# A change to a kernel

A Trainium2 kernel in Tile for eight cores. Each change is traced through the code before it is run; then its result is given, and at the end why.

## The inputs

The reference program's inputs, by name, type and shape, before any split over the cores:

~~~text
L0_attn_x: bfloat16 [4, 1024, 128]
L0_attn_ln_g: bfloat16 [128]
L0_attn_ln_b: bfloat16 [128]
L0_attn_Wq: bfloat16 [128, 128]
L0_attn_bq: bfloat16 [128]
L0_attn_Wk: bfloat16 [128, 128]
L0_attn_bk: bfloat16 [128]
L0_attn_Wv: bfloat16 [128, 128]
L0_attn_bv: bfloat16 [128]
L0_ffn_g_shared: bfloat16 [128]
L0_ffn_W1_s: bfloat16 [2, 128, 512]
L0_ffn_b1_s: bfloat16 [2, 512]
L0_ffn_W2_s: bfloat16 [2, 512, 128]
L0_ffn_b2_s: bfloat16 [2, 128]
L0_ffn_g_routed: bfloat16 [128]
L0_ffn_W1_r: bfloat16 [8, 128, 512]
L0_ffn_b1_r: bfloat16 [8, 512]
L0_ffn_W2_r: bfloat16 [8, 512, 128]
L0_ffn_b2_r: bfloat16 [8, 128]
L0_ffn_centroids: bfloat16 [128, 8]
~~~

## The kernel

This version passes the check below.

~~~python
import concourse.bass as bass
from concourse import mybir
from concourse.masks import make_identity
F32 = mybir.dt.float32
FR = mybir.dt.float32r
BF16 = mybir.dt.bfloat16
I32 = mybir.dt.int32
U32 = mybir.dt.uint32
ALU = mybir.AluOpType
AF = mybir.ActivationFunctionType
AX = mybir.AxisListType
G = 4
WARM = 10
EG = 6
SCALE = 1.0 / (8.0 ** 0.5)
L_LO, L_HI = 2.0 ** -60, 2.0 ** 100
EPS = 1e-5
RMS_EPS = 1.1920928955078125e-07
E_CONST = 2.718281828459045
def input_shard_spec():
    return {"L0_attn_x": (("core_a", "core_b"), None, None)}
def flat(ap):
    return ap.rearrange("p a b -> p (a b)")
def kernel(tc, ins, outs):
    nc = tc.nc
    with (
        tc.sbuf_pool(name="const", bufs=1) as cp,
        tc.sbuf_pool(name="work", bufs=1) as wp,
        tc.psum_pool(name="ps", bufs=1) as pp,
    ):
        with tc.manual_schedule():
            _body(tc, nc, ins, outs[0], cp, wp, pp)
def _body(tc, nc, ins, out, cp, wp, pp):
    x = ins["L0_attn_x"][0]
    pid = nc.partition_id()
    half = pid & 1
    DV, PO, AC, PE = nc.vector, nc.gpsimd, nc.scalar, nc.tensor
    x_sb = cp.tile([128, 8, 128], BF16, name="x_sb")
    xo_sb = cp.tile([128, 4, 128], BF16, name="xo_sb")
    wq_raw = cp.tile([128, 128], BF16, name="wq_raw")
    wk_raw = cp.tile([128, 128], BF16, name="wk_raw")
    wv = cp.tile([128, 128], BF16, name="wv")
    brow_raw = cp.tile([1, 2, 128], BF16, name="brow_raw")
    colb = cp.tile([128, 4], BF16, name="colb")
    g0b = cp.tile([128, 2], BF16, name="g0b")
    bv_bc = cp.tile([128, 128], BF16, name="bv_bc")
    w1 = cp.tile([128, 10, 512], BF16, name="w1")
    w1z = cp.tile([128, 10, 512], BF16, name="w1z")
    w1p = cp.tile([128, 10, 512], BF16, name="w1p")
    w2 = cp.tile([128, 10, 4, 128], BF16, name="w2")
    b2 = cp.tile([10, 128], BF16, name="b2")
    cent_b = cp.tile([128, 8], BF16, name="cent_b")
    xr = x.rearrange("(t p) d -> p t d", p=128)
    nc.sync.dma_start(out=x_sb[:, 0:4, :], in_=xr[:, 0:4, :])
    nc.scalar.dma_start(out=x_sb[:, 4:8, :], in_=xr[:, 4:8, :])
    AC.preload_act_table_set("natural_log_exp_and_others")
    sy = nc.sync.dma_start
    sy(out=wk_raw[:], in_=ins["L0_attn_Wk"][:, :])
    sy(out=wq_raw[:], in_=ins["L0_attn_Wq"][:, :])
    sy(out=colb[:, 0:1], in_=ins["L0_attn_ln_g"][:, None])
    sy(out=colb[:, 1:2], in_=ins["L0_attn_ln_b"][:, None])
    sy(out=brow_raw[:, 0, :], in_=ins["L0_attn_bq"][None, :])
    sy(out=brow_raw[:, 1, :], in_=ins["L0_attn_bk"][None, :])
    sy(out=wv[:], in_=ins["L0_attn_Wv"][:, :])
    sy(out=bv_bc[:], in_=ins["L0_attn_bv"][None, :].broadcast_to([128, 128]))
    sy(out=colb[:, 2:3], in_=ins["L0_ffn_g_shared"][:, None])
    sy(out=colb[:, 3:4], in_=ins["L0_ffn_g_routed"][:, None])
    sy(out=g0b[:, 0:1], in_=ins["L0_ffn_g_shared"][None, 0:1].broadcast_to([128, 1]))
    sy(out=g0b[:, 1:2], in_=ins["L0_ffn_g_routed"][None, 0:1].broadcast_to([128, 1]))
    for nm, lo, hi in (("s", 0, 2), ("r", 2, 10)):
        a = ins["L0_ffn_W1_" + nm]
        sy(out=w1[:, lo:hi, :], in_=a.rearrange("e c h -> c e h"))
        sy(out=w1z[:, lo:hi, :], in_=a.rearrange("e c h -> c e h")[0:1, :, :].broadcast_to([128, hi - lo, 512]))
    sy(
        out=xo_sb[:],
        in_=x[bass.ds(half * 512, 512), :].rearrange("(t p) d -> p t d", p=128),
    )
    sy(out=w2[:, 0:2, :, :], in_=ins["L0_ffn_W2_s"].rearrange("e (a p) c -> p e a c", p=128))
    sy(out=w2[:, 2:10, :, :], in_=ins["L0_ffn_W2_r"].rearrange("e (a p) c -> p e a c", p=128))
    sy(out=b2[0:8, :], in_=ins["L0_ffn_b2_r"][:, :])
    sy(out=b2[8:10, :], in_=ins["L0_ffn_b2_s"][:, :])
    sy(out=cent_b[:], in_=ins["L0_ffn_centroids"][:, :])
    idb = cp.tile([128, 128], BF16, name="idb")
    idf = cp.tile([128, 128], F32, name="idf")
    idr = cp.tile([128, 128], FR, name="idr")
    wqp = cp.tile([128, 16, 32], FR, name="wqp")
    wkp = cp.tile([128, 16, 32], FR, name="wkp")
    wvr = cp.tile([128, 128], FR, name="wvr")
    brow = cp.tile([1, 2, 16, 32], BF16, name="brow")
    ones = cp.tile([1, 2], BF16, name="ones")
    col = cp.tile([128, 4], F32, name="col")
    g0f = cp.tile([128, 2], F32, name="g0f")
    qkb = cp.tile([128, 2, 4], F32, name="qkb")
    vaug = cp.tile([128, 8, 16, 32], BF16, name="vaug")
    lall = cp.tile([128, 2, 4, 2, 4], F32, name="lall")
    iota8 = cp.tile([128, 2, 8], F32, name="iota8")
    iota8i = cp.tile([128, 2, 8], I32, name="iota8i")
    expc = cp.tile([128, 16], F32, name="expc")
    mhalf = cp.tile([128, 2], F32, name="mhalf")
    ones2 = cp.tile([128, 2], F32, name="ones2")
    qp = cp.tile([128, G, 512], FR, name="qp")
    kp = cp.tile([128, G, 1024], FR, name="kp")
    xnT = cp.tile([128, 1024], FR, name="xnT")
    y_tok = cp.tile([128, 4, 128], F32, name="y_tok")
    flag = cp.tile([1, 1], I32, name="flag")
    warm = cp.tile([128, 512], BF16, name="warm")
    DV.memset(warm[:], 0.0)
    DV.memset(ones[:], 1.0)
    DV.memset(brow[:], 0.0)
    DV.memset(brow[:, 1, :, 8:9], 1.0)
    make_identity(nc, idb[:])
    PO.memset(wkp[:].bitcast(F32), 0.0)
    PO.memset(wqp[:].bitcast(F32), 0.0)
    make_identity(nc, idf[:])
    PO.memset(vaug[:, :, :, 9:32], 0.0)
    PO.memset(vaug[:, :, :, 8:9], 1.0)
    PO.memset(expc[:], E_CONST)
    PO.memset(ones2[:], 1.0)
    PO.memset(mhalf[:], -0.5)
    PO.iota(iota8i[:], pattern=[[0, 2], [1, 8]], base=0, channel_multiplier=0)
    PO.tensor_copy(iota8[:], iota8i[:])
    z = wp.tile([128, 8, 128], FR, name="z")
    st1 = wp.tile([128, 8, 6], F32, name="st1")
    mv1 = wp.tile([128, 8, 2], F32, name="mv1")
    r1 = wp.tile([128, 8], F32, name="r1")
    nmr = wp.tile([128, 8], F32, name="nmr")
    def stats1(hh):
        sl = slice(4 * hh, 4 * hh + 4)
        for t in range(4 * hh, 4 * hh + 4):
            DV.bn_stats(st1[:, t, :], x_sb[:, t, :])
        for t in range(4 * hh, 4 * hh + 4):
            DV.bn_aggr(mv1[:, t, :], st1[:, t, :])
        DV.tensor_scalar(r1[:, sl], mv1[:, sl, 1], 1.0 + EPS, EPS * EPS, ALU.mult, ALU.add)
    def rstd1(hh):
        sl = slice(4 * hh, 4 * hh + 4)
        AC.activation(r1[:, sl], r1[:, sl], AF.Ln)
        AC.activation(r1[:, sl], r1[:, sl], AF.Exp, scale=-0.5)
    def z_act(t):
        AC.activation(z[:, t, :], x_sb[:, t, :], AF.Identity, scale=r1[:, t : t + 1], bias=nmr[:, t : t + 1])
    stats1(0)
    rstd1(0)
    for t in range(4, 8):
        DV.bn_stats(st1[:, t, :], x_sb[:, t, :])
    DV.scalar_tensor_tensor(nmr[:, 0:4], mv1[:, 0:4, 0], -1.0, r1[:, 0:4], ALU.mult, ALU.mult)
    z_act(0)
    for t in range(4, 8):
        DV.bn_aggr(mv1[:, t, :], st1[:, t, :])
    DV.tensor_scalar(r1[:, 4:8], mv1[:, 4:8, 1], 1.0 + EPS, EPS * EPS, ALU.mult, ALU.add)
    z_act(1)
    rstd1(1)
    z_act(2)
    DV.tensor_copy(idr[:], idb[:])
    DV.tensor_copy(wkp[:, :, 0:8], wk_raw[:].rearrange("p (h d) -> p h d", d=8))
    DV.tensor_copy(col[:, 0:2], colb[:, 0:2])
    for t in (3, 4, 5, 6, 7):
        DV.tensor_scalar(z[:, t, :], x_sb[:, t, :], mv1[:, t, 0:1], r1[:, t : t + 1], ALU.subtract, ALU.mult)
    for i in (1, 0):
        DV.tensor_copy(brow[:, i, :, 0:8], brow_raw[:, i, :].rearrange("p (h d) -> p h d", d=8))
    DV.tensor_copy(wqp[:, :, 0:8], wq_raw[:].rearrange("p (h d) -> p h d", d=8))
    def stile():
        return pp.tile([128, 2, 512], F32, name="s", tag="s", bufs=3)
    def mtile(dt=F32):
        return pp.tile([128, 512 * 4 // mybir.dt.size(dt)], dt, name="m", tag="m", bufs=1)
    def ytile():
        return pp.tile([128, 512], F32, name="y", tag="y", bufs=1)
    wps = stile()
    for _ in range(WARM):
        PE.matmul(wps[:, 0, :], lhsT=warm[:, 0:128], rhs=warm[:], start=True, stop=True)
    tx = stile()
    for t in range(8):
        PE.matmul(tx[:, t // 4, (t % 4) * 128 : (t % 4) * 128 + 128], lhsT=z[:, t, :], rhs=idr[:], start=True, stop=True)
    bq = mtile()
    for i in range(2):
        for g in range(G):
            c = 2 * (4 * i + g)
            PE.matmul(bq[:, c : c + 2], lhsT=flat(brow[:, i, 4 * g : 4 * g + 4, :]), rhs=ones[:], start=True, stop=True)
    AC.activation(xnT[:, 0:512], tx[:, 0, :], AF.Identity, scale=col[:, 0:1], bias=col[:, 1:2])
    DV.tensor_scalar(xnT[:, 512:1024], tx[:, 1, :], col[:, 0:1], col[:, 1:2], ALU.mult, ALU.add)
    DV.tensor_copy(
        qkb[:].rearrange("p i g -> p (i g)"), bq[:, 0:16].rearrange("p (k two) -> p k two", two=2)[:, :, 0]
    )
    def project(ps, g, i, lo, n, eng):
        wpad = (wqp, wkp)[i]
        dst = (qp, kp)[i][:, g, lo : lo + n]
        rhs = xnT[:, bass.ds(half * 512 + lo, n)] if i == 0 else xnT[:, lo : lo + n]
        PE.matmul(ps, lhsT=flat(wpad[:, 4 * g : 4 * g + 4, :]), rhs=rhs, start=True, stop=True)
        b = qkb[:, i, g : g + 1]
        if eng is AC:
            AC.activation(dst, ps, AF.Identity, bias=b)
        else:
            DV.tensor_scalar(dst, ps, b, None, ALU.add)
    def values(k):
        vp = mtile()
        for u in range(4):
            t = 4 * k + u
            PE.matmul(vp[:, u * 128 : u * 128 + 128], lhsT=xnT[:, t * 128 : t * 128 + 128], rhs=wvr[:], start=True, stop=True)
        for u in range(0, 4, 2):
            t = 4 * k + u
            DV.tensor_tensor(
                vaug[:, t : t + 2, :, 0:8],
                vp[:, u * 128 : u * 128 + 256].rearrange("p (u h d) -> p u h d", u=2, d=8),
                bv_bc[:].rearrange("p (h d) -> p h d", d=8).unsqueeze(1).broadcast_to([128, 2, 16, 8]),
                ALU.add,
            )
    quads = [(hf, g, k) for hf in range(2) for g in range(G) for k in range(4)]
    NQ = len(quads)
    ptile = {}
    yt = {}
    def scores(q):
        hf, g, k = quads[q]
        s = [stile(), stile()]
        for u in range(2):
            kt = 2 * k + u
            for j in range(4):
                PE.matmul(
                    s[j // 2][:, j % 2, u * 256 : u * 256 + 256],
                    lhsT=kp[32 * j : 32 * j + 32, g, kt * 128 : kt * 128 + 128],
                    rhs=qp[32 * j : 32 * j + 32, g, hf * 256 : hf * 256 + 256],
                    start=True,
                    stop=True,
                    tile_position=(32 * j, 0),
                )
        p = wp.tile([128, 4, 512], BF16, name="p", tag="p", bufs=4)
        for c in range(2):
            AC.activation(p[:, 2 * c : 2 * c + 2, :], s[c][:], AF.Exp, scale=SCALE)
        ptile[q] = p
    def av(q):
        hf, g, k = quads[q]
        if k == 0:
            yt[hf, g] = ytile()
        for u in range(2):
            kt = 2 * k + u
            for j in range(4):
                PE.matmul(
                    yt[hf, g][32 * j : 32 * j + 32, 0:256],
                    lhsT=vaug[:, kt, 4 * g + j, :],
                    rhs=ptile[q][:, j, u * 256 : u * 256 + 256],
                    start=(kt == 0),
                    stop=(kt == 7),
                    tile_position=(0, 32 * j),
                )
        if k == 3:
            finish_a(hf, g)
    def finish_a(hf, g):
        yT = wp.tile([128, 256], F32, name="yT", tag="yT", bufs=2)
        DV.tensor_copy(yT[:], yt[hf, g][:, 0:256])
        yt[hf, g] = yT
    def finish_b(hf, g):
        yT = yt[hf, g]
        tp = mtile()
        for t in range(2):
            PE.transpose(tp[:, t * 128 : t * 128 + 128], yT[:, t * 128 : t * 128 + 128], idf[:])
        tv = tp[:, 0:256].rearrange("p (t j r) -> p t j r", t=2, r=32)
        lv = lall[:, hf, g, :, :]
        rc = wp.tile([128, 2, 4], F32, name="rc", tag="rc", bufs=2)
        DV.reciprocal(rc[:], tv[:, :, :, 8])
        dst = y_tok[:, 2 * hf : 2 * hf + 2, 32 * g : 32 * g + 32]
        DV.tensor_tensor(
            dst.rearrange("p t (j d) -> p t j d", d=8),
            tv[:, :, :, 0:8],
            rc[:].unsqueeze(3).broadcast_to([128, 2, 4, 8]),
            ALU.mult,
        )
        DV.tensor_copy(lv, tv[:, :, :, 8])
        DV.tensor_tensor(dst, dst, xo_sb[:, 2 * hf : 2 * hf + 2, 32 * g : 32 * g + 32], ALU.add)
    vd = {}
    def verdict_a():
        lf = lall[:].rearrange("p a b c d -> p (a b c d)")
        m = wp.tile([128, 64], F32, name="gm")
        mn = wp.tile([128, 1], F32, name="gmn")
        DV.tensor_single_scalar(m[:], lf, L_LO, ALU.is_ge)
        DV.scalar_tensor_tensor(m[:], lf, L_HI, m[:], ALU.is_le, ALU.mult)
        DV.tensor_reduce(mn[:], m[:], AX.X, ALU.min)
        vd[0] = mn
    def verdict_b():
        mn = vd[0]
        tot = mtile()
        PE.matmul(tot[0:1, 0:2], lhsT=mn[:], rhs=ones2[:], start=True, stop=True)
        vd[0] = tot
    def verdict_c():
        tot = vd[0]
        DV.tensor_single_scalar(flag[:], tot[0:1, 0:1], 127.5, ALU.is_ge)
    g0w = [False]
    def fold(e):
        k = 0 if e < 2 else 1
        if not g0w[0]:
            g0w[0] = True
            DV.tensor_copy(col[:, 2:4], colb[:, 2:4])
            DV.tensor_copy(g0f[:], g0b[:])
        PO.tensor_scalar(w1z[:, e, :], w1z[:, e, :], g0f[:, k : k + 1], None, ALU.mult)
        DV.scalar_tensor_tensor(
            w1p[:, e, :], w1[:, e, :], col[:, 2 + k : 3 + k], w1z[:, e, :], ALU.mult, ALU.subtract
        )
        if e == 9:
            sy(out=w1p[0:1, 0:2, :], in_=ins["L0_ffn_b1_s"][None, :, :])
            sy(out=w1p[0:1, 2:10, :], in_=ins["L0_ffn_b1_r"][None, :, :])
    def row_max():
        mx = wp.tile([128, 4, 16], F32, name="mx")
        for t in range(4):
            for h in range(16):
                g, j = h // 4, h % 4
                s = stile()
                for c in range(2):
                    PE.matmul(
                        s[:, c, :],
                        lhsT=qp[32 * j : 32 * j + 32, g, t * 128 : t * 128 + 128],
                        rhs=kp[32 * j : 32 * j + 32, g, c * 512 : c * 512 + 512],
                        start=True, stop=True, tile_position=(32 * j, 0),
                    )
                DV.tensor_reduce(mx[:, t, h : h + 1], s[:, 0:2, :], AX.XY, ALU.max, negate=True)
        aug = wp.tile([128, 4, 16, 32], F32, name="aug")
        DV.memset(aug[:], 0.0)
        DV.tensor_copy(aug[:, :, :, 8], mx[:])
        for t in range(4):
            for g in range(G):
                a = mtile()
                PE.transpose(a[:, 0:128], flat(aug[:, t, 4 * g : 4 * g + 4, :]), idf[:])
                d = qp[:, g, t * 128 : t * 128 + 128]
                DV.tensor_tensor(d, d, a[:, 0:128], ALU.add)
    mv2 = wp.tile([128, 4, 2], F32, name="mv2")
    rr = wp.tile([128, 2, 2, 2], F32, name="rr")
    rrv = wp.tile([128, 2, 2, 2], F32, name="rrv")
    un = wp.tile([128, 4, 128], F32, name="un")
    uhT = wp.tile([128, 512], BF16, name="uhT")
    ulT = wp.tile([128, 512], BF16, name="ulT")
    u1T = wp.tile([128, 512], BF16, name="u1T")
    gt = wp.tile([128, 4, 8], F32, name="gt")
    gT = wp.tile([10, 512], BF16, name="gT")
    acc = wp.tile([128, 4, 128], F32, name="acc")
    ob = wp.tile([128, 4, 128], BF16, name="ob")
    hA = wp.tile([128, 10, 4, 256], BF16, name="hA")
    def ln2(hf):
        st = wp.tile([128, 2, 6], F32, name="st2", tag="st2", bufs=2)
        for t in range(2):
            DV.bn_stats(st[:, t, :], y_tok[:, 2 * hf + t, :])
        for t in range(2):
            DV.bn_aggr(mv2[:, 2 * hf + t, :], st[:, t, :])
        var = mv2[:, 2 * hf : 2 * hf + 2, 1]
        DV.tensor_scalar(rrv[:, hf, 1, :], var, 1.0 + RMS_EPS, RMS_EPS * EPS, ALU.mult, ALU.add)
        DV.tensor_scalar(rrv[:, hf, 0, :], var, EPS, None, ALU.add)
        PO.tensor_tensor(rr[:, hf, 1, :], rrv[:, hf, 1, :], mhalf[:], ALU.pow)
        PO.tensor_tensor(rr[:, hf, 0, :], rrv[:, hf, 0, :], mhalf[:], ALU.pow)
    def ln2_b(hf):
        for t in range(2):
            tt = 2 * hf + t
            DV.tensor_scalar(
                un[:, tt, :], y_tok[:, tt, :], mv2[:, tt, 0:1], rr[:, hf, 1, t : t + 1], ALU.subtract, ALU.mult
            )
    def u_transpose(hf):
        up = mtile()
        for t in range(2):
            PE.transpose(up[:, t * 128 : t * 128 + 128], un[:, 2 * hf + t, :], idf[:])
        hs = slice(256 * hf, 256 * hf + 256)
        DV.tensor_copy(uhT[:, hs], up[:, 0:256])
        DV.tensor_copy(u1T[:, hs], uhT[:, hs])
        DV.memset(u1T[0:1, hs], 1.0)
        DV.tensor_tensor(ulT[:, hs], up[:, 0:256], uhT[:, hs], ALU.subtract)
    rt = {}
    rtile = {}
    def router1(hf):
        lgt = mtile()
        lg = lgt[:, 0:16].rearrange("p (t e) -> p t e", e=8)
        for t in range(2):
            ts = slice((2 * hf + t) * 128, (2 * hf + t) * 128 + 128)
            PE.matmul(lg[:, t, :], lhsT=uhT[:, ts], rhs=cent_b[:], start=True, stop=False)
            PE.matmul(lg[:, t, :], lhsT=ulT[:, ts], rhs=cent_b[:], start=False, stop=True)
        def w(name, shape, dt=F32):
            if (name, hf) not in rtile:
                rtile[name, hf] = cp.tile(shape, dt, name=f"{name}{hf}")
            return rtile[name, hf]
        r2i = w("r2i", [128, 2])
        DV.reciprocal(r2i[:], rr[:, hf, 1, :])
        DV.scalar_tensor_tensor(r2i[:], r2i[:], -1.0, rr[:, hf, 0, :], ALU.mult, ALU.mult)
        sc = w("sc", [128, 2, 8])
        DV.tensor_tensor(sc[:], lg, r2i[:].unsqueeze(2).broadcast_to([128, 2, 8]), ALU.mult)
        PO.tensor_tensor(sc[:], expc[:].rearrange("p (t e) -> p t e", e=8), sc[:], ALU.pow)
        rt[hf] = (w, sc)
    def router2(hf):
        w, sc = rt[hf]
        DV.tensor_scalar(sc[:], sc[:], 1.0, None, ALU.add)
        DV.reciprocal(sc[:], sc[:])
        ssum = w("ssum", [128, 2])
        DV.tensor_reduce(ssum[:], sc[:], AX.X, ALU.add)
        DV.reciprocal(ssum[:], ssum[:])
        m8 = w("m8", [128, 2, 8])
        i8 = w("i8", [128, 2, 8], U32)
        for t in range(2):
            DV.max(m8[:, t, :], sc[:, t, :])
        for t in range(2):
            DV.max_index(i8[:, t, :], m8[:, t, :], sc[:, t, :])
        i2 = w("i2", [128, 2, 2])
        DV.tensor_copy(i2[:], i8[:, :, 0:2])
        ma = w("ma", [128, 2, 8])
        mb = w("mb", [128, 2, 8])
        DV.tensor_tensor(ma[:], iota8[:], i2[:, :, 0:1].broadcast_to([128, 2, 8]), ALU.is_equal)
        DV.tensor_tensor(mb[:], iota8[:], i2[:, :, 1:2].broadcast_to([128, 2, 8]), ALU.is_equal)
        DV.tensor_tensor(ma[:], ma[:], mb[:], ALU.add)
        gth = gt[:, 2 * hf : 2 * hf + 2, :]
        DV.tensor_tensor(sc[:], sc[:], ssum[:].unsqueeze(2).broadcast_to([128, 2, 8]), ALU.mult)
        DV.tensor_tensor(gth, sc[:], ma[:], ALU.mult)
        gb = w("gb", [128, 2, 10], BF16)
        DV.memset(gb[:], 1.0)
        DV.tensor_copy(gb[:, :, 0:8], gth)
        rt[hf] = gb
    def router3(hf):
        gb = rt[hf]
        gp = mtile(BF16)
        for t in range(2):
            PE.transpose(gp[0:10, t * 128 : t * 128 + 128], gb[:, t, :], idb[:])
        DV.tensor_copy(gT[:, 256 * hf : 256 * hf + 256], gp[0:10, 0:256])
    def residual(hf):
        for t in range(2 * hf, 2 * hf + 2):
            PO.tensor_scalar(
                acc[:, t, :], y_tok[:, t, :], mv2[:, t, 0:1], rr[:, hf, 0, t - 2 * hf : t - 2 * hf + 1],
                ALU.subtract, ALU.mult,
            )
        tt = slice(2 * hf, 2 * hf + 2)
        PO.tensor_tensor(acc[:, tt, :], acc[:, tt, :], y_tok[:, tt, :], ALU.add)
    def up_a(e, a):
        hp = mtile()
        for u in range(2):
            PE.matmul(
                hp[:, u * 256 : u * 256 + 256], lhsT=w1p[:, e, (a + u) * 128 : (a + u) * 128 + 128], rhs=u1T[:, 0:256],
                start=True, stop=True,
            )
        DV.tensor_copy(hA[:, e, a : a + 2, :], hp[:].rearrange("p (u t) -> p u t", u=2))
    oflip = [0]
    def otile():
        oflip[0] ^= 1
        return mtile() if oflip[0] else ytile()
    def shared_mm(ov, h, t):
        for e in (0, 1):
            for a in range(4):
                PE.matmul(ov, lhsT=h(e, a), rhs=w2[:, e, a, :], start=(e == 0 and a == 0), stop=False)
        PE.matmul(ov, lhsT=gT[:, t * 128 : t * 128 + 128], rhs=b2[:], start=False, stop=True)
    def routed_mm(ov, h, e):
        for a in range(4):
            PE.matmul(ov, lhsT=h(e, a), rhs=w2[:, e, a, :], start=(a == 0), stop=(a == 3))
    def combine(ov, e, t):
        dst = ob if e == 9 else acc
        DV.scalar_tensor_tensor(dst[:, t, :], ov, gt[:, t, e - 2 : e - 1], acc[:, t, :], ALU.mult, ALU.add)
    pj, pq = stile(), stile()
    project(pj[:, 0, 0:256], 0, 1, 0, 256, DV)
    project(pq[:, 0, 0:256], 0, 0, 0, 256, AC)
    project(pj[:, 1, 0:256], 0, 1, 256, 256, DV)
    DV.tensor_copy(wvr[:], wv[:])
    hTA = [cp.tile([128, 4, 256], BF16, name=f"hTA{e}") for e in range(10)]
    def gelu_a(e):
        AC.activation(hTA[e][:], hA[:, e, :, :], AF.Gelu)
    def down_a(e):
        o = otile()
        for t in range(2):
            ov = o[:, t * 128 : t * 128 + 128]
            def h(ee, a, t=t):
                return hTA[ee][:, a, t * 128 : t * 128 + 128]
            if e == 1:
                shared_mm(ov, h, t)
            else:
                routed_mm(ov, h, e)
        if e == 1:
            DV.tensor_tensor(acc[:, 0:2, :], acc[:, 0:2, :], o[:, 0:256].rearrange("p (t c) -> p t c", c=128), ALU.add)
        else:
            for t in range(2):
                combine(o[:, t * 128 : t * 128 + 128], e, t)
    def front(first):
        early, late = {}, {}
        def at(d, i, f):
            d.setdefault(i, []).append(f)
        def proj(g, i, lo, n):
            return lambda: project(mtile()[:, 0:n], g, i, lo, n, DV)
        if first:
            at(late, 0, proj(0, 1, 512, 512))
            at(early, 1, proj(1, 0, 0, 256))
            at(late, 1, lambda: values(0))
            at(late, 2, lambda: values(1))
            at(late, 3, proj(1, 1, 0, 512))
            at(late, 4, proj(1, 1, 512, 512))
            at(late, 5, proj(2, 0, 0, 256))
            at(late, 7, proj(2, 1, 0, 512))
            at(late, 8, proj(2, 1, 512, 512))
            at(late, 9, proj(3, 0, 0, 256))
            at(late, 11, proj(3, 1, 0, 512))
            at(late, 12, proj(3, 1, 512, 512))
            for q, g in ((10, 0), (13, 1), (15, 2), (16, 3)):
                at(late, q, proj(g, 0, 256, 256))
            for e, q in enumerate((2, 3, 4, 5, 7, 8, 9, 11, 12, 13)):
                at(late, q, lambda e=e: fold(e))
        for g in range(G):
            if g < 3:
                at(late, 4 * g + 6, lambda g=g: finish_b(0, g))
                at(late, 16 + 4 * g + 6, lambda g=g: finish_b(1, g))
        at(early, 18, lambda: (finish_b(0, 3), ln2(0), ln2_b(0)))
        at(early, 19, lambda: u_transpose(0))
        at(late, 19, lambda: residual(0))
        at(early, 20, lambda: router1(0))
        at(early, 23, lambda: router2(0))
        at(early, 25, lambda: router3(0))
        ups = [(e, a) for e in range(EG) for a in (0, 2)]
        for n, (e, a) in enumerate(ups):
            at(late, 20 + n, lambda e=e, a=a: up_a(e, a))
        for q in range(NQ):
            scores(q)
            for f in early.get(q, ()):
                f()
            if q >= 2:
                av(q - 2)
            for f in late.get(q, ()):
                f()
        av(NQ - 2)
        av(NQ - 1)
        for e in range(5):
            gelu_a(e)
        finish_b(1, 3)
        verdict_a()
        verdict_b()
        ln2(1)
        verdict_c()
    front(True)
    ok = nc.values_load(flag[0:1, 0:1], min_val=0, max_val=1)
    with tc.If(ok == 0, preferred_fallthrough_block=False):
        row_max()
        front(False)
    ev = [cp.tile([128, 8, n * 128], BF16, name=f"ev{k}") for k, n in enumerate((2, 1, 1))]
    jobs = [(t, (e, e + 1)) for t in (2, 3) for e in range(0, 10, 2)]
    hpB, hB = {}, {}
    def up_b(n):
        t, es = jobs[n]
        hpB[n] = stile()
        for c, e in enumerate(es):
            for a in range(4):
                PE.matmul(
                    hpB[n][:, c, a * 128 : a * 128 + 128],
                    lhsT=w1p[:, e, a * 128 : a * 128 + 128],
                    rhs=u1T[:, t * 128 : t * 128 + 128],
                    start=True, stop=True,
                )
    def gelu_b(n):
        t, es = jobs[n]
        hs = wp.tile([128, 2, 512], BF16, name="hTB", tag="hTB", bufs=4)
        if n == len(jobs) - 1:
            for c in range(2):
                AC.activation(hs[:, c, :], hpB[n][:, c, :], AF.Gelu)
        else:
            AC.activation(hs[:], hpB[n][:], AF.Gelu)
        for c, e in enumerate(es):
            hB[t, e] = hs[:, c, :]
    def down_b(n):
        t, es = jobs[n]
        o = otile()
        def h(e, a):
            return hB[t, e][:, a * 128 : a * 128 + 128]
        if es[0] == 0:
            ov = o[:, 0:128]
            shared_mm(ov, h, t)
            DV.tensor_tensor(acc[:, t, :], acc[:, t, :], ov, ALU.add)
            return
        for c, e in enumerate(es):
            routed_mm(o[:, c * 128 : c * 128 + 128], h, e)
        for c, e in enumerate(es):
            combine(o[:, c * 128 : c * 128 + 128], e, t)
    with tc.collective(replica_groups=[list(range(8))], shared_outs=[v[:] for v in ev], sems=3) as cc:
        def send(k, tiles):
            src = ob[:, tiles[0] : tiles[-1] + 1, :].rearrange("p t c -> p (t c)")
            cc.remote_dma_broadcast_einops(ev[k][:], src, remote_sem=cc.sems[k], repeat="R p f -> S p R f")
        def direct(e):
            hp = stile()
            for a in range(4):
                PE.matmul(
                    hp[:, a // 2, (a % 2) * 256 : (a % 2) * 256 + 256],
                    lhsT=w1p[:, e, a * 128 : a * 128 + 128], rhs=u1T[:, 0:256], start=True, stop=True,
                )
            AC.activation(hTA[e][:].rearrange("p a t -> p (a t)"), hp[:].rearrange("p b c -> p (b c)"), AF.Gelu)
        gelu_a(5)
        direct(6)
        ln2_b(1)
        u_transpose(1)
        direct(7)
        down_a(1)
        router1(1)
        down_a(2)
        direct(8)
        down_a(3)
        router2(1)
        direct(9)
        down_a(4)
        down_a(5)
        up_b(0)
        down_a(6)
        router3(1)
        residual(1)
        up_b(1)
        down_a(7)
        up_b(2)
        down_a(8)
        down_a(9)
        send(0, (0, 1))
        for n in range(len(jobs)):
            gelu_b(n)
            if n + 3 < len(jobs):
                up_b(n + 3)
            down_b(n)
            if n == 4:
                send(1, (2,))
        send(2, (3,))
        for k in range(3):
            cc.wait_inc(cc.sems[k], 16, acquire=[ev[k][:]])
    ov = out[:, :, :].flatten().rearrange("(r t p d) -> p r t d", t=4, p=128, d=128)
    for k, n, t in ((0, 0, 0), (0, 1, 1), (1, 0, 2), (2, 0, 3)):
        eng = (nc.sync, nc.scalar)[t % 2]
        eng.dma_start(out=ov[:, :, t, :], in_=ev[k][:, :, n * 128 : n * 128 + 128])
~~~

## The check

Each version is built for the chip and then run in the instruction-level simulator with its race detector on. The run must end, and the outputs must be finite and agree with the reference within bounds. A version can fail by a data race, a semaphore race, a deadlock, NaN or inf, wrong values, a read of memory that it has not written, or a refusal by the build. The simulator fills memory that was never written with NaN and refuses most reads of bytes that still belong to an earlier tile. Tile gives a tile its slot at its first write; tiles of one tag take their slots in the order in which the code first writes them, while other ready work may be reordered; a deadlock over slots is found when the kernel is built. The race detector takes semaphore waits and drains, with what follows from them, as order. Queue order serves between TensorE's matmuls and transposes, except in the row-tile case below; on another engine it does not order a compute instruction's write after an earlier compute instruction's read, whatever the distance. It also counts as data races, when nothing orders them, two engines on one PSUM bank and 32-partition quadrant, reads included; two matmuls from different row tiles of one tiling mode into one bank and quadrant; and two Pool instructions in which different Q7 cores both read or both write the same 16 partitions, the cores being counted from each operand's start partition. A wait on an engine's compute instruction covers its earlier compute instructions. Most reads of SBUF or PSUM bytes last written under another tensor's name are refused, padding included.

## Change 1, to the kernel above

~~~diff
--- before.py
+++ after.py
@@ -12,6 +12,7 @@
 G = 4
 WARM = 10
 EG = 6
+FILL = (512, 256, 0)
 SCALE = 1.0 / (8.0 ** 0.5)
 L_LO, L_HI = 2.0 ** -60, 2.0 ** 100
 EPS = 1e-5
@@ -68,9 +69,10 @@
     sy(out=g0b[:, 0:1], in_=ins["L0_ffn_g_shared"][None, 0:1].broadcast_to([128, 1]))
     sy(out=g0b[:, 1:2], in_=ins["L0_ffn_g_routed"][None, 0:1].broadcast_to([128, 1]))
     for nm, lo, hi in (("s", 0, 2), ("r", 2, 10)):
-        a = ins["L0_ffn_W1_" + nm]
-        sy(out=w1[:, lo:hi, :], in_=a.rearrange("e c h -> c e h"))
-        sy(out=w1z[:, lo:hi, :], in_=a.rearrange("e c h -> c e h")[0:1, :, :].broadcast_to([128, hi - lo, 512]))
+        a = ins["L0_ffn_W1_" + nm].rearrange("e c h -> c e h")
+        sy(out=w1[1:128, lo:hi, :], in_=a[1:128, :, :])
+        sy(out=w1[0:1, lo:hi, :], in_=ins["L0_ffn_b1_" + nm][None, :, :])
+        sy(out=w1z[1:128, lo:hi, :], in_=a[0:1, :, :].broadcast_to([127, hi - lo, 512]))
     sy(
         out=xo_sb[:],
         in_=x[bass.ds(half * 512, 512), :].rearrange("(t p) d -> p t d", p=128),
@@ -115,6 +117,7 @@
     PO.memset(vaug[:, :, :, 9:32], 0.0)
     PO.memset(vaug[:, :, :, 8:9], 1.0)
     PO.memset(expc[:], E_CONST)
+    PO.memset(w1z[0:1, :, :], 0.0)
     PO.memset(ones2[:], 1.0)
     PO.memset(mhalf[:], -0.5)
     PO.iota(iota8i[:], pattern=[[0, 2], [1, 8]], base=0, channel_multiplier=0)
@@ -206,9 +209,11 @@
     NQ = len(quads)
     ptile = {}
     yt = {}
-    def scores(q):
+    def scores(q, fill=0):
         hf, g, k = quads[q]
         s = [stile(), stile()]
+        if fill:
+            PE.matmul(s[0][:, 0, 0:fill], lhsT=warm[:, 0:128], rhs=warm[:, 0:fill], start=True, stop=True)
         for u in range(2):
             kt = 2 * k + u
             for j in range(4):
@@ -285,38 +290,87 @@
         k = 0 if e < 2 else 1
         if not g0w[0]:
             g0w[0] = True
-            DV.tensor_copy(col[:, 2:4], colb[:, 2:4])
-            DV.tensor_copy(g0f[:], g0b[:])
+            PO.tensor_copy(col[:, 2:4], colb[:, 2:4])
+            PO.memset(col[0:1, 2:4], 1.0)
+            PO.tensor_copy(g0f[:], g0b[:])
         PO.tensor_scalar(w1z[:, e, :], w1z[:, e, :], g0f[:, k : k + 1], None, ALU.mult)
+    def fold_b(e):
+        k = 0 if e < 2 else 1
         DV.scalar_tensor_tensor(
             w1p[:, e, :], w1[:, e, :], col[:, 2 + k : 3 + k], w1z[:, e, :], ALU.mult, ALU.subtract
         )
-        if e == 9:
-            sy(out=w1p[0:1, 0:2, :], in_=ins["L0_ffn_b1_s"][None, :, :])
-            sy(out=w1p[0:1, 2:10, :], in_=ins["L0_ffn_b1_r"][None, :, :])
-    def row_max():
-        mx = wp.tile([128, 4, 16], F32, name="mx")
-        for t in range(4):
-            for h in range(16):
-                g, j = h // 4, h % 4
-                s = stile()
-                for c in range(2):
-                    PE.matmul(
-                        s[:, c, :],
-                        lhsT=qp[32 * j : 32 * j + 32, g, t * 128 : t * 128 + 128],
-                        rhs=kp[32 * j : 32 * j + 32, g, c * 512 : c * 512 + 512],
-                        start=True, stop=True, tile_position=(32 * j, 0),
-                    )
-                DV.tensor_reduce(mx[:, t, h : h + 1], s[:, 0:2, :], AX.XY, ALU.max, negate=True)
-        aug = wp.tile([128, 4, 16, 32], F32, name="aug")
+    def shifted_attention():
+        qf, kf = (a[:].rearrange("p g n -> p (g n)") for a in (qp, kp))
+        vf = vaug[:].rearrange("p t h r -> p (t h r)")
+        aug = cp.tile([128, 4, 32], F32, name="aug")
+        ysum = cp.tile([128, 256], F32, name="ysum")
+        kst = cp.tile([128, 1024], FR, name="kst")
+        qst = cp.tile([128, 256], FR, name="qst")
+        vst = cp.tile([128, 2, 128], BF16, name="vst")
         DV.memset(aug[:], 0.0)
-        DV.tensor_copy(aug[:, :, :, 8], mx[:])
-        for t in range(4):
-            for g in range(G):
+        with tc.For_i(0, 4, 1) as g:
+            with tc.For_i(0, 4, 1) as t:
+                qs = bass.ds(g * 512 + t * 128, 128)
+                DV.tensor_copy(kst[:], kf[:, bass.ds(g * 1024, 1024)])
+                DV.tensor_copy(qst[:, 0:128], qf[:, qs])
+                for j in range(4):
+                    s = hpA[6 + j % 3]
+                    for c in range(2):
+                        PE.matmul(
+                            s[:, c, :],
+                            lhsT=qst[32 * j : 32 * j + 32, 0:128],
+                            rhs=kst[32 * j : 32 * j + 32, c * 512 : c * 512 + 512],
+                            start=True, stop=True, tile_position=(32 * j, 0),
+                        )
+                    DV.tensor_reduce(aug[:, j, 8:9], s[:], AX.XY, ALU.max, negate=True)
                 a = mtile()
-                PE.transpose(a[:, 0:128], flat(aug[:, t, 4 * g : 4 * g + 4, :]), idf[:])
-                d = qp[:, g, t * 128 : t * 128 + 128]
-                DV.tensor_tensor(d, d, a[:, 0:128], ALU.add)
+                PE.transpose(a[:, 0:128], flat(aug[:]), idf[:])
+                DV.tensor_tensor(qf[:, qs], qf[:, qs], a[:, 0:128], ALU.add)
+        with tc.For_i(0, 2, 1) as hf:
+            with tc.For_i(0, 4, 1) as g:
+                DV.memset(ysum[:], 0.0)
+                with tc.For_i(0, 4, 1) as k:
+                    s = [hpA[6], hpA[7]]
+                    p = wp.tile([128, 4, 512], BF16, name="p", tag="p", bufs=4)
+                    y = ytile()
+                    DV.tensor_copy(kst[:, 0:256], kf[:, bass.ds(g * 1024 + k * 256, 256)])
+                    DV.tensor_copy(qst[:], qf[:, bass.ds(g * 512 + hf * 256, 256)])
+                    for u in range(2):
+                        DV.tensor_copy(vst[:, u, :], vf[:, bass.ds(k * 1024 + u * 512 + g * 128, 128)])
+                    for u in range(2):
+                        for j in range(4):
+                            PE.matmul(
+                                s[j // 2][:, j % 2, u * 256 : u * 256 + 256],
+                                lhsT=kst[32 * j : 32 * j + 32, u * 128 : u * 128 + 128],
+                                rhs=qst[32 * j : 32 * j + 32, :],
+                                start=True, stop=True, tile_position=(32 * j, 0),
+                            )
+                    for c in range(2):
+                        AC.activation(p[:, 2 * c : 2 * c + 2, :], s[c][:], AF.Exp, scale=SCALE)
+                    for u in range(2):
+                        for j in range(4):
+                            PE.matmul(
+                                y[32 * j : 32 * j + 32, 0:256],
+                                lhsT=vst[:, u, j * 32 : j * 32 + 32],
+                                rhs=p[:, j, u * 256 : u * 256 + 256],
+                                start=(u == 0), stop=(u == 1), tile_position=(0, 32 * j),
+                            )
+                    DV.tensor_tensor(ysum[:], ysum[:], y[:, 0:256], ALU.add)
+                tp = mtile()
+                for t in range(2):
+                    PE.transpose(tp[:, t * 128 : t * 128 + 128], ysum[:, t * 128 : t * 128 + 128], idf[:])
+                tv = tp[:, 0:256].rearrange("p (t j r) -> p t j r", t=2, r=32)
+                rc = wp.tile([128, 2, 4], F32, name="rc", tag="rc", bufs=2)
+                DV.reciprocal(rc[:], tv[:, :, :, 8])
+                yn = wp.tile([128, 2, 32], F32, name="yn")
+                DV.tensor_tensor(
+                    yn[:].rearrange("p t (j d) -> p t j d", d=8),
+                    tv[:, :, :, 0:8],
+                    rc[:].unsqueeze(3).broadcast_to([128, 2, 4, 8]),
+                    ALU.mult,
+                )
+                at2 = (slice(None), bass.ds(hf * 2, 2), bass.ds(g * 32, 32))
+                DV.tensor_tensor(y_tok[at2], yn[:], xo_sb[at2], ALU.add)
     mv2 = wp.tile([128, 4, 2], F32, name="mv2")
     rr = wp.tile([128, 2, 2, 2], F32, name="rr")
     rrv = wp.tile([128, 2, 2, 2], F32, name="rrv")
@@ -462,13 +516,13 @@
         else:
             for t in range(2):
                 combine(o[:, t * 128 : t * 128 + 128], e, t)
-    def front(first):
+    def front():
         early, late = {}, {}
         def at(d, i, f):
             d.setdefault(i, []).append(f)
         def proj(g, i, lo, n):
             return lambda: project(mtile()[:, 0:n], g, i, lo, n, DV)
-        if first:
+        if True:
             at(late, 0, proj(0, 1, 512, 512))
             at(early, 1, proj(1, 0, 0, 256))
             at(late, 1, lambda: values(0))
@@ -483,8 +537,9 @@
             at(late, 12, proj(3, 1, 512, 512))
             for q, g in ((10, 0), (13, 1), (15, 2), (16, 3)):
                 at(late, q, proj(g, 0, 256, 256))
-            for e, q in enumerate((2, 3, 4, 5, 7, 8, 9, 11, 12, 13)):
-                at(late, q, lambda e=e: fold(e))
+            for e, q in enumerate((6, 7, 8, 9, 11, 12, 13, 14, 15, 16)):
+                at(early, q - 2, lambda e=e: fold(e))
+                at(late, q, lambda e=e: fold_b(e))
         for g in range(G):
             if g < 3:
                 at(late, 4 * g + 6, lambda g=g: finish_b(0, g))
@@ -499,27 +554,57 @@
         for n, (e, a) in enumerate(ups):
             at(late, 20 + n, lambda e=e, a=a: up_a(e, a))
         for q in range(NQ):
-            scores(q)
-            for f in early.get(q, ()):
-                f()
+            busy = sum(q in d for d in (early, late))
+            scores(q, FILL[min(busy, 2)] if q else 0)
+            for fn in early.get(q, ()):
+                fn()
             if q >= 2:
                 av(q - 2)
-            for f in late.get(q, ()):
-                f()
+            for fn in late.get(q, ()):
+                fn()
+        direct_mm(6)
         av(NQ - 2)
+        direct_mm(7)
         av(NQ - 1)
-        for e in range(5):
+        for e in range(6):
             gelu_a(e)
         finish_b(1, 3)
+        direct_mm(8)
         verdict_a()
         verdict_b()
         ln2(1)
         verdict_c()
-    front(True)
+    hpA = {}
+    def direct_mm(e):
+        if e not in hpA:
+            hpA[e] = stile()
+        for a in range(4):
+            PE.matmul(
+                hpA[e][:, a // 2, (a % 2) * 256 : (a % 2) * 256 + 256],
+                lhsT=w1p[:, e, a * 128 : a * 128 + 128], rhs=u1T[:, 0:256], start=True, stop=True,
+            )
+    def direct_gelu(e):
+        AC.activation(
+            hTA[e][:].rearrange("p a t -> p (a t)"), hpA[e][:].rearrange("p b c -> p (b c)"), AF.Gelu
+        )
+    front()
     ok = nc.values_load(flag[0:1, 0:1], min_val=0, max_val=1)
     with tc.If(ok == 0, preferred_fallthrough_block=False):
-        row_max()
-        front(False)
+        shifted_attention()
+        ln2(0)
+        ln2_b(0)
+        u_transpose(0)
+        residual(0)
+        router1(0)
+        router2(0)
+        router3(0)
+        for e in range(EG):
+            for a in (0, 2):
+                up_a(e, a)
+            gelu_a(e)
+        for e in (6, 7, 8):
+            direct_mm(e)
+        ln2(1)
     ev = [cp.tile([128, 8, n * 128], BF16, name=f"ev{k}") for k, n in enumerate((2, 1, 1))]
     jobs = [(t, (e, e + 1)) for t in (2, 3) for e in range(0, 10, 2)]
     hpB, hB = {}, {}
@@ -562,35 +647,26 @@
         def send(k, tiles):
             src = ob[:, tiles[0] : tiles[-1] + 1, :].rearrange("p t c -> p (t c)")
             cc.remote_dma_broadcast_einops(ev[k][:], src, remote_sem=cc.sems[k], repeat="R p f -> S p R f")
-        def direct(e):
-            hp = stile()
-            for a in range(4):
-                PE.matmul(
-                    hp[:, a // 2, (a % 2) * 256 : (a % 2) * 256 + 256],
-                    lhsT=w1p[:, e, a * 128 : a * 128 + 128], rhs=u1T[:, 0:256], start=True, stop=True,
-                )
-            AC.activation(hTA[e][:].rearrange("p a t -> p (a t)"), hp[:].rearrange("p b c -> p (b c)"), AF.Gelu)
-        gelu_a(5)
-        direct(6)
+        for e in (6, 7, 8):
+            direct_gelu(e)
+        down_a(1)
         ln2_b(1)
         u_transpose(1)
-        direct(7)
-        down_a(1)
+        direct_mm(9)
+        direct_gelu(9)
         router1(1)
         down_a(2)
-        direct(8)
+        up_b(0)
         down_a(3)
         router2(1)
-        direct(9)
         down_a(4)
+        up_b(1)
         down_a(5)
-        up_b(0)
-        down_a(6)
         router3(1)
         residual(1)
-        up_b(1)
+        down_a(6)
+        up_b(2)
         down_a(7)
-        up_b(2)
         down_a(8)
         down_a(9)
         send(0, (0, 1))
~~~

### Trace

1. The diff, in order.
 - `FILL` is a new constant.
 - W1 loads: `w1[1:128]` from W1, `w1[0:1]` from b1, `w1z[1:128]` from a broadcast over 127 partitions.
 - Pool memsets `w1z[0:1]`.
 - `scores` gains a filler matmul into `s[0]`, bank 0.
 - `fold` splits: Pool writes `col[:, 2:4]`, `g0f`, `w1z`; DV writes `w1p` in `fold_b`. The late b1 DMAs go.
 - `row_max` becomes `shifted_attention`, with dynamic loops, new `cp` tiles, and scores in `hpA[6..8]`.
 - `front` runs once; `direct_mm(6..8)` take three `s` slots and a sixth `gelu_a` is added.
 - The If body recomputes half 0.
 - The tail is reordered.

2. Does row 0 of `w1p` still hold b1? Pool copies `col[:, 2:4]`, then `PO.memset(col[0:1, 2:4], 1.0)`. Row 0 of `w1z` is 0, and times g0f stays 0. So `w1p[0] = b1 * 1 - 0 = b1`. Rows 1 to 127 give `w1*g - w1[0]*g0`, the old value. Both W1 slices are written for experts 0:2 and 2:10, and b1 is `[1, 2, 512]` or `[1, 8, 512]`. Every byte of `w1` and `w1z` has a writer under its own name before `fold`.

3. Can the Pool pair on `col` go wrong? Both operands start at partition 0, so core 0 writes partition 0 in both, and the overlapping writes are a dependency that Tile tracks. The Trainium skill's GPSIMD page warns of a different core's partitions, which is not met here. DV's `col[:, 0:2]` is other bytes. The DMA into `w1z[1:128]` and the memset of row 0 share no bytes.

4. Do 127 partitions hurt the DMA? By the Trainium skill's DMA page, 127 is prime, so k is 1. The larger load has 127 * 8 = 1016 runs of 1 KiB on that engine, far below 65,535. It is slow, and completion still counts to 16.

5. Fold timing. Expert 0: `fold` at early 4, `fold_b` at late 6. Expert 4: early 9, late 11. Expert 9: early 14, late 16. First consumer: `up_a(0, 0)` at late 20. `fold(0)` runs first and sets `g0w`, so `col` and `g0f` precede each use. DV's reads of Pool's results are cross-engine dependencies that Tile tracks.

6. Filler: can `PE.matmul(s[0][:, 0, 0:fill], ...)` collide with the scores? It has no tile position and spans K = 128, M = 128. Next into that bank is j = 0, u = 0 at columns 0:256, then u = 1 at 256:512. q = 0 passes `fill=0`; an idle q gives 512, which is one bank of 512 fp32; one busy dict gives 256; two give 0. The conflict rule needs two row tiles of one tiling mode; the filler is in the full mode, and between such TensorE writes queue order serves. Each score matmul has `start=True`, and both overwrite all filled columns before Exp reads. `warm` is memset on DV at the start. The first writes of `s` tiles keep their order.

7. Do three held `s` slots lock? The tag has 3 buffers of two banks; with m and y that is 8. `direct_mm(6)` waits for the second Exp of q = 30; `direct_mm(7)` and `(8)` wait for the two of q = 31. Exp 30 needs the p slot of 26 and Exp 31 that of 27, released by `av(26)` and `av(27)`, issued at q = 28 and 29, before. Nothing up to the collective block asks for another `stile()`: `finish_b` and `verdict_b` use m. After it, `direct_gelu(6, 7, 8)` frees all three; `direct_mm(9)` takes the first, `up_b(0)` the second, `up_b(1)` the third, and `up_b(2)` the first again after `direct_gelu(9)`. `up_b(3)` follows `gelu_b(0)`. No cycle.

8. Sixth gelu: `hA[5]` is filled by `up_a(5, 0)` at late 30 and `up_a(5, 2)` at late 31, before the gelu loop.

9. Shift phase. g, t from 0 to 3: `qs` begins at g*512 + t*128; last is 1536 + 384, ending at 2048. `kst` takes g*1024, ending at 4096. j = 0, 1, 2 use `hpA[6]`, `[7]`, `[8]`; j = 3 returns to `hpA[6]`. Row tiles 0 and 3 then meet in one bank: is that ordered? `tensor_reduce` of j = 0 reads the tile after its matmuls, and j = 3 must wait for that read, so the chain orders them. Across trips, the loop's back edge is a full barrier. `aug` holds -max in column 8 of each head; the transpose puts it in partitions 32j+8, where `qp` is 0 and `kp` is 1 from `brow`. The shift lands where it should.

10. Attention phase. hf 0..1, g 0..3, k 0..3. `kst[:, 0:256]` starts at g*1024 + k*256; `vst` at k*1024 + u*512 + g*128, the (2k+u, 4g) block of `vaug`; at k = 3, u = 1, g = 3 it ends at 3072 + 512 + 384 + 128 = 4096. Score banks: j picks one of four, u reuses the same row tile. Output quadrants are one per j, `start=(u == 0)`, and `ysum`, memset per (hf, g), adds four trips. `rc` and `yn` repeat `finish_b`'s arithmetic, and `y_tok[at2]` gets head columns g*32 and tiles hf*2. All matmul operands are static; only DV takes dynamic offsets. Each PSUM-reading DV op has one PSUM tensor input.

11. After the loops the If redoes `ln2(0)` through `router3(0)`, `residual(0)`, up and gelu 0 to 5, `direct_mm(6..8)` and `ln2(1)`. `acc[:, 0:2]` has had no `down_a` yet, so rewriting it is whole. `ln2_b(1)`, `u_transpose(1)`, `router1(1)` and `residual(1)` come later, outside. `router1(0)` reuses its cached tiles. Stale inf from the first pass is overwritten everywhere it is read.

12. Space: new tiles are aug 512, ysum 1024, kst 4096, qst 1024, vst 512, yn 256 bytes; the old `aug` (8192) and `mx` are gone. Usage shrinks.

13. Tail: `down_a(1)` needs `gT[:, 0:256]`, `hTA[0]`, `hTA[1]`: ready. `up_b(0)` needs the second half of `u1T`, written by the earlier `u_transpose(1)`. `down_a(9)` follows `direct_gelu(9)`. `residual(1)` precedes every `down_b`. `otile` alternation with the m users on PE has each tile read by DV before the next.

14. Weighing: no place led to a failure. The riskiest new access is the filler in a bank that a row tile writes next; it closes on the differing tiling mode with queue order and `start=True`. The hpA[6] reuse at j = 3 closes on `DV.tensor_reduce(aug[:, j, 8:9], s[:], ...)`. Some risk remains in how the builder takes dynamic loops inside the If. The forecast is a pass.

Verdict before the run: it passes the check (chance of passing: 77 in 100).

### Result

The version passed the check.

## Why change 1 passed

A near version deadlocked:

~~~text
concourse.bass_interp.DeadlockException: Deadlock detected!
Tile s_1352 (needed by I-1326, BassTileLoopBlock from kernel.py::311) is waiting for a slot of tag 's' (without tag= or offset=, a tile's tag is its name) of pool 'ps' (bufs=3); all of that tag's slots are held by s_1241, s_1254, s_1283.
If the tiles on a line above must be live at the same time, raise bufs= for their tag or give some of them another tag.
Core 0, ins I-1371, BassTileLoopBlock from kernel.py::329 deadlocked waiting for instruction I-1357, InstMatmult from kernel.py::319 to complete in instruction I-1371
[cut]
~~~

From that version to this one:

~~~diff
--- before.py
+++ after.py
@@ -315,5 +315,5 @@
                 DV.tensor_copy(qst[:, 0:128], qf[:, qs])
                 for j in range(4):
-                    s = stile()
+                    s = hpA[6 + j % 3]
                     for c in range(2):
                         PE.matmul(
@@ -331,5 +331,5 @@
                 DV.memset(ysum[:], 0.0)
                 with tc.For_i(0, 4, 1) as k:
-                    s = [stile(), stile()]
+                    s = [hpA[6], hpA[7]]
                     p = wp.tile([128, 4, 512], BF16, name="p", tag="p", bufs=4)
                     y = ytile()
~~~

The place most likely to break is the supply of `s` slots inside the If. The tag has `bufs=3`, and `direct_mm(6)`, `direct_mm(7)` and `direct_mm(8)` take all three before `values_load`. They stay live past the join, because `direct_gelu(e)` for 6, 7 and 8 runs only in the collective block. A fourth `s` tile requested inside the If therefore has no slot. Here the arm requests none: the shift phase writes `s = hpA[6 + j % 3]`, the attention phase `s = [hpA[6], hpA[7]]`, and `direct_mm` allocates only `if e not in hpA`. Overwriting them is sound, since the arm then calls `direct_mm` for 6, 7 and 8 again.

The near version had `stile()` on those two lines. Its message says a loop block needs `s_1352`, while all slots are held by `s_1241`, `s_1254` and `s_1283`. By the code these are the three `hpA` tiles: they are the last of the tag first written before the arm, and no reader before the If ends releases them. The loop could not start until they were released, and their readers come after the If. The deciding rule, that a tag's slots must suffice for the tiles live at once, comes from the message; the count comes from the code. That build gave no program.

On a chip. No chip run of this version is shown, and a pass in the simulator leaves that open.

The trace in hindsight. The forecast was right. Step 7 decided it: three two-bank buffers are held, and "Nothing up to the collective block asks for another `stile()`", which is true of the If body too; steps 1 and 9 name the `hpA` reuse. The new tiles recount to 7424 bytes against 8448 removed. Step 14 names the filler matmul as the riskiest access, while the near version's run points to the slots. The pass settles that the builder accepts the dynamic loops inside the If. Whether the checked inputs take that arm is not shown, so the arithmetic of steps 9 to 11 rests on the code.

To carry over. When a change keeps tiles of a tag live across an If, count that tag's slots and, if those tiles hold them all, check that no line inside the arm, dynamic loops included, requests another tile of it.
